# A change to a kernel

A Trainium2 kernel in raw Bass. Each change is traced through the code before it is run; then its result is given, and at the end why.

## The inputs

The reference program's inputs, by name, type and shape:

~~~text
x: float32 [8, 1024, 128]
adj: float32 [8, 1024, 1024]
L0_gnn_W_t: float32 [128, 128]
L0_gnn_b_t: float32 [128]
L0_gnn_W_h: float32 [128, 128]
L0_gnn_theta: float32 [128, 128]
L0_ffn_Wr: float32 [128, 8]
L0_ffn_W1s: float32 [128, 512]
L0_ffn_b1s: float32 [512]
L0_ffn_W2s: float32 [512, 128]
L0_ffn_b2s: float32 [128]
L0_ffn_W1p: float32 [8, 128, 512]
L0_ffn_b1p: float32 [8, 512]
L0_ffn_W2p: float32 [8, 512, 128]
L0_ffn_b2p: float32 [8, 128]
L1_gnn_W_lin: float32 [128, 128]
L1_gnn_b_lin: float32 [128]
L1_gnn_W_q: float32 [128, 128]
L1_gnn_W_k: float32 [128, 128]
L1_gnn_ln_g: float32 [128]
L1_gnn_ln_b: float32 [128]
L1_ffn_W_fx: float32 [512, 128]
L1_ffn_b_fx: float32 [512]
L1_ffn_W_x: float32 [512, 128]
L1_ffn_b_x: float32 [512]
L1_ffn_W_slice: float32 [64, 64]
L1_ffn_b_slice: float32 [64]
L1_ffn_temperature: float32 [1, 8, 1, 1]
L1_ffn_hy_in_w: float32 [1168, 512]
L1_ffn_hy_conv_w: float32 [640, 3]
L1_ffn_hy_conv_b: float32 [640]
L1_ffn_hy_dt_bias: float32 [8]
L1_ffn_hy_A_log: float32 [8]
L1_ffn_hy_D: float32 [8]
L1_ffn_hy_fcD_w: float32 [8, 512]
L1_ffn_hy_norm_w: float32 [512]
L1_ffn_hy_out_w: float32 [512, 512]
L1_ffn_out_w: float32 [128, 512]
L1_ffn_out_b: float32 [128]
~~~

## The kernel

This version passes the check below. Parts that the changes do not touch are left out, as marked.

~~~python
import concourse.bass as bass
from concourse import mybir
from contextlib import ExitStack
fp32 = mybir.dt.float32
fp32r = mybir.dt.float32r
ALU = mybir.AluOpType
ACT = mybir.ActivationFunctionType
AX = mybir.AxisListType
P = 128
B, N, D = 8, 1024, 128
T = N // P
HALF = 512
# ... lines 13 to 16 left out
GS = 512
G = 256
RT, ST = G // P, GS // P
# ... lines 20 to 22 left out
LEADING = 10
ROUTED = 2 * TOK // G + E_N - 1
# ... lines 25 to 29 left out
ROWS = E_N * CAP + E_N * G
NW, NR = 5, 9
i32, u32 = mybir.dt.int32, mybir.dt.uint32
class Chain:
    def __init__(self, eng, sem):
        self.eng, self.sem, self.base, self.n = eng, sem, 0, 0
    def at(self, base):
        self.base, self.n = base, 0
    def step(self, ins):
        ins.then_inc(self.sem, 1)
        self.n += 1
    def wait(self):
        self.eng.wait_ge(self.sem, self.base + self.n)
    def link(self, ins):
        self.step(ins)
        self.wait()
# ... lines 46 to 53 left out
def exists(i):
    return not isinstance(i, int) or i < B
def wait(eng, sem, value):
    if not isinstance(value, int) or value > 0:
        eng.wait_ge(sem, value)
def tiled(x):
    return x.rearrange("(t p) d -> p t d", p=P)
def transposes(pe, out, src, ident):
    last = []
    for t in range(T):
        mm = pe.transpose(out[:, t, :], src[:, t, :], ident[:, :])
        if t % 4 == 3:
            last.append(mm)
    return last
# ... lines 68 to 72 left out
        self.mean = [sb(f"mean{u}", [P, T]) for u in range(2)]
        self.ve = [sb(f"ve{u}", [P, T]) for u in range(2)]
        self.rstd = [sb(f"rstd{u}", [P, T]) for u in range(2)]
        self.var_ready, self.rstd_ready = sem("var_ready"), sem("rstd_ready")
        self.step = sem("norm_step")
    def stats(self, dve, x, i, u):
        chain = Chain(dve, self.step)
        chain.at(3 * i)
        st, sums = self.st, self.sums
        for t in range(T):
            ins = dve.bn_stats(st[:, t, :], x[:, t, :])
        chain.link(ins)
        dve.tensor_tensor(sums[:, :, :], st[:, :, 1:3], st[:, :, 4:6], ALU.add)
        chain.link(dve.tensor_tensor(self.dm[:, :], st[:, :, 1], st[:, :, 4], ALU.subtract))
        dve.tensor_scalar(self.mean[u][:, :], sums[:, :, 0], 0.5, None, ALU.mult)
        dve.scalar_tensor_tensor(out=self.dm2[:, :], in0=self.dm[:, :], scalar=0.25, in1=self.dm[:, :],
                                 op0=ALU.mult, op1=ALU.mult)
        chain.link(dve.tensor_scalar(self.var[:, :], sums[:, :, 1], 1.0 / D, LN_EPS, ALU.mult, ALU.add))
        dve.tensor_tensor(self.ve[u][:, :], self.var[:, :], self.dm2[:, :], ALU.add).then_inc(self.var_ready, 1)
    def power(self, pool, power, i, u):
        pool.wait_ge(self.var_ready, i + 1)
        pool.tensor_tensor(self.rstd[u][:, :], self.ve[u][:, :], power[:, 0:T], ALU.pow).then_inc(self.rstd_ready, 1)
    def apply(self, dve, x, xn, i, u):
        dve.wait_ge(self.rstd_ready, i + 1)
        for t in range(T):
            ins = dve.tensor_scalar(xn[:, t, :], x[:, t, :], self.mean[u][:, t:t + 1], self.rstd[u][:, t:t + 1],
                                    ALU.subtract, ALU.mult)
        return ins
# ... lines 101 to 112 left out
def front_stage(nc, x_in, x_mid, xT_all, sums, rows, ys, kept, adjT, W_t, b_t, W_h, theta, Wr, blobs, ident, results, x0, W3, next_w, gathered,
                done_sems):
    with ExitStack() as ctx:
        sb = lambda name, shape, dt=fp32: ctx.enter_context(nc.sbuf_tensor("a_" + name, shape, dt))
        ps = lambda name, shape: ctx.enter_context(nc.psum_tensor("a_" + name, shape, fp32))
        def sem(name):
            done_sems.append(ctx.enter_context(nc.semaphore("a_" + name)))
            return done_sems[-1]
        W = sb("W", [P, 3, D])
        bias = sb("bias", [P, D])
# ... lines 123 to 125 left out
        power = sb("power", [P, T])
# ... lines 127 to 130 left out
        first_i, first = sb("first_i", [P, E_N], i32), sb("first", [P, E_N])
        X = [sb(f"X{u}", [P, T, D]) for u in range(2)]
        R = [sb(f"R{u}", [P, T, D]) for u in range(2)]
        A = [sb(f"A{u}", [P, T * N]) for u in range(3)]
        xn, xnT = sb("xn", [P, T, D]), sb("xnT", [P, N])
# ... lines 136 to 138 left out
        shift = [sb(f"shift{k}", [P, T]) for k in range(2)]
# ... lines 140 to 143 left out
        O, E = sb("O", [P, T, D]), sb("E", [P, T, D])
        S = [[sb(f"S{u}{k}", [P, T, ROW]) for k in range(2)] for u in range(3)]
# ... lines 146 to 149 left out
        top = [sb(f"top{k}", [P, T]) for k in range(2)]
        best, gap, th = sb("best", [P, T]), sb("gap", [P, T]), sb("th", [P, T])
        both, upto, pos = sb("both", [P, E_N, T]), sb("upto", [P, E_N, T]), sb("pos", [P, E_N, T])
# ... lines 153 to 171 left out
        Y = [carve(0, (3 + u) * GS, [ST, D]) for u in range(3)]
# ... lines 173 to 179 left out
        TP = ps("TP", [P, T, P])
        DG = ps("DG", [P, N])
        FG = ps("FG", [P, 2, HALF])
        AG = ps("AG", [P, N])
        LG = FG[:, 0, 3 * D:3 * D + T * E_N].rearrange("p (t e) -> p t e", t=T)
# ... lines 185 to 189 left out
        w_loaded, consts = sem("w_loaded"), sem("consts")
        x_loaded = [sem(f"x_loaded{u}") for u in range(2)]
# ... lines 192 to 196 left out
        xn_ready, xnT_psum, xnT_ready = sem("xn_ready"), sem("xnT_psum"), sem("xnT_ready")
# ... lines 198 to 208 left out
        dve_step = sem("dve_step")
# ... lines 210 to 250 left out
            def load_x(i):
                wait(sp, xn_ready, i - 1)
                sp.dma_start(X[i % 2][:, :, :], tiled(x_in[i])).then_inc(x_loaded[i % 2], 16)
# ... lines 254 to 473 left out
            def logits(r):
                pe.wait_ge(x2T_ready, NH * r + NH)
                pe.wait_ge(H_ready, T * min(r + 3, B))
                for t in range(T):
                    mm = pe.matmul(LG[:, t, :], x2T[r % 2][:, t * P:(t + 1) * P], Wg[:, :], start=True, stop=True)
                mm.then_inc(logits_psum, 1)
# ... lines 480 to 593 left out
            def copy_xnT(i):
                for h in range(NH):
                    act.wait_ge(xnT_psum, NH * i + h + 1)
                    act.activation(xnT[:, half(h)], TP[:, 4 * h:4 * h + 4, :].rearrange("p t n -> p (t n)"),
                                   ACT.Copy).then_inc(xnT_ready, 1)
# ... lines 599 to 684 left out
        def _(dve):
# ... lines 686 to 693 left out
            def make_shift(n, k, i, done):
                dve.wait_ge(n.rstd_ready, i + 1)
                if i > 0:
                    if k == 0:
                        dve.wait_ge(xn_ready, i)
                    else:
                        dve.wait_ge(s_ready, 2 * i)
                dve.scalar_tensor_tensor(out=shift[k][:, :], in0=n.mean[i % 2][:, :], scalar=-1.0, in1=n.rstd[i % 2][:, :],
                                         op0=ALU.mult, op1=ALU.mult).then_inc(done, 1)
# ... lines 703 to 802 left out
            def read_y(g):
# ... lines 804 to 808 left out
                if is_routed(g):
# ... lines 810 to 812 left out
                    for t in range(RT):
                        ins = dve.tensor_scalar(Y[u][:, t, :], Y[u][:, t, :], rows_of(g)[:, t, D:D + 1], None, ALU.mult)
# ... lines 815 to 869 left out
HEADS, HD = 4, D // 4
# ... lines 871 to 874 left out
SIDE = {0: ("k1", 0), 1: ("q1", 0), 2: ("deg1", -1), 3: ("y0", -2), 5: ("y1", -2), 6: ("x0", 0), 7: ("x1", 0),
# ... lines 876 to 878 left out
def side_counts():
    order = [(what, 0) for what in ("xn0", "xn1", "q0", "k0")]
    for i in range(B + 2):
        for n in range(STEPS):
            what, shift = SIDE.get(n, (None, 0))
# ... lines 884 to 886 left out
def attention_gnn_stage(nc, x_in, ys, slots, kept, X, W, x_out, adjT, b_lin, ln_g, ln_b, ident, gathered,
                        done_sems):
    with ExitStack() as ctx:
        sb = lambda name, shape, dt=fp32: ctx.enter_context(nc.sbuf_tensor("c_" + name, shape, dt))
        ps = lambda name, shape: ctx.enter_context(nc.psum_tensor("c_" + name, shape, fp32))
        sem = lambda name: ctx.enter_context(nc.semaphore("c_" + name))
        bias, gain, shift = sb("bias", [P, D]), sb("gain", [P, D]), sb("shift", [P, D])
        ones = sb("ones", [P, HD])
        power = sb("power", [P, T * HEADS])
        AH = [sb(f"AH{r}", [P, HEADS, HALF]) for r in range(UNITS)]
        A = [sb(f"A{b}", [P, HALF]) for b in range(ADJ_BUFS)]
        Q, K = sb("Q", [P, N]), sb("K", [P, N])
        Y, R = sb("Y", [P, T, D]), sb("R", [P, T, D])
        Gt = [sb(f"G{k}", [P, T, D]) for k in range(2)]
        xnT, YT = sb("xnT", [P, N]), sb("YT", [P, N])
# ... lines 902 to 905 left out
        S = ps("S", [P, HEADS, HALF])
# ... lines 907 to 909 left out
        w_loaded, consts = sem("w_loaded"), sem("consts")
        x_loaded, r_loaded, stored = sem("x_loaded"), sem("r_loaded"), sem("stored")
        adj_loaded = [sem(f"adj_loaded{b}") for b in range(ADJ_BUFS)]
        norm_in = LayerNorm(lambda n, s: sb("i" + n, s), lambda n: sem("i" + n))
        norm_y = LayerNorm(lambda n, s: sb("y" + n, s), lambda n: sem("y" + n))
        pair_ready, x_ready, x_kept = sem("pair_ready"), sem("x_ready"), sem("x_kept")
        xn_ready = sem("xn_ready")
# ... lines 917 to 920 left out
        qk_ready, xs_ready = sem("qk_ready"), sem("xs_ready")
        y_psum, yT_ready, yg_ready = sem("y_psum"), sem("yT_ready"), sem("yg_ready")
        shifted, out_ready = sem("shifted"), sem("out_ready")
        dve_step = sem("dve_step")
        block = ctx.enter_context(nc.Block())
        full = side_counts()
        by_head = lambda a: a.rearrange("p t (h c) -> p t h c", h=HEADS)
        quarter = lambda a: a.rearrange("p (t n) -> p t n", n=P)
        flat = lambda a: a.rearrange("p t d -> p (t d)")
        row = lambda b: b.rearrange("(a n) -> a n", a=1).to_broadcast([P, D])
        cols = lambda half: slice(half * HALF, (half + 1) * HALF)
        tiles = lambda half: slice(half * 4, half * 4 + 4)
# ... lines 933 to 935 left out
        def _(sp):
# ... lines 937 to 944 left out
            def load_x(i):
                sp.wait_ge(side_full, full["xn1", i - 1])
                sp.dma_start(X[:, :, :], tiled(x_in[i])).then_inc(x_loaded, 16)
# ... lines 948 to 1100 left out
        def _(act):
            def copy_xnT(i, half):
                act.wait_ge(side_full, full[f"xn{half}", i])
                act.activation(xnT[:, cols(half)], M[:, :], ACT.Copy).then_inc(side_free, 1)
            def copy_qk(dst, i, name):
                act.wait_ge(side_full, full[name, i])
                act.activation(dst[:, cols(int(name[-1]))], M[:, :], ACT.Copy).then_inc(side_free, 1)
            def copy_Y(i, half):
                wait(act, side_full, full[f"y{half}", i - 1] if i > 0 else 0)
                act.wait_ge(y_psum, STEPS * i + T * half + T)
                act.activation(YT[:, cols(half)], YA[:, half, :], ACT.Copy).then_inc(yT_ready, 1)
            def copy_degrees(i, half):
# ... lines 1113 to 1117 left out
                act.activation(DS[:, :], DG[:, :], ACT.Copy).then_inc(ds_ready, 1)
            act.wait_ge(consts, 2)
# ... lines 1120 to 1124 left out
            for i in range(B + 2):
                for n in range(STEPS):
                    g = STEPS * i + n
                    if is_graph(i):
                        act.wait_ge(s_psum, g + 1)
                        wait(act, y_psum, g - UNITS + 1)
                        act.activation(AH[g % UNITS][:, :, :], S[:, :, :], ACT.Sigmoid, scale=HD ** -0.5).then_inc(att_ready, 1)
# ... lines 1132 to 1151 left out
        def _(dve):
            chain = Chain(dve, dve_step)
            dve.wait_ge(consts, 2)
# ... lines 1155 to 1160 left out
            def stats_x(i):
                dve.wait_ge(x_ready, i)
                norm_in.stats(dve, X, i - 1, (i - 1) % 2)
            def apply_x(i):
                dve.wait_ge(x_kept, 16 * i)
                norm_in.apply(dve, X, X, i - 1, (i - 1) % 2).then_inc(xn_ready, 1)
            def read_degrees(i, half):
                dve.wait_ge(side_full, full[f"deg{half}", i])
                found = M[:, :].rearrange("p (c h k) -> p c h k", c=4, h=HEADS)[:, :, :, 0]
                wait(dve, raw_ready, 2 * i + half - 1)
                dve.tensor_scalar(deg[:, tiles(half), :], found, 1.1754944e-38, None, ALU.max).then_inc(deg_ready, 1)
                dve.tensor_scalar(mask[:, tiles(half), :], found, 0.0, None, ALU.is_gt).then_inc(side_free, 1)
            def scale_X(i, half):
# ... lines 1174 to 1176 left out
                chain.link(dve.tensor_tensor(d[:, tiles(half), :], raw[:, tiles(half), :], mask[:, tiles(half), :], ALU.mult))
                if i > 0:
                    dve.wait_ge(y_psum, STEPS * (i - 1) + T + 4 * half + 4)
                dve.tensor_tensor(by_head(XT[:, tiles(half), :]), by_head(XR[:, tiles(half), :]),
                                  d[:, tiles(half), :].unsqueeze(3).to_broadcast([P, 4, HEADS, HD]),
                                  ALU.mult).then_inc(xs_ready, 1)
            def scale_Y(i, half):
                dve.wait_ge(side_full, full[f"y{half}", i])
                if half == 0:
                    wait(dve, stored, 16 * i)
                dve.tensor_tensor(by_head(Y[:, tiles(half), :]), by_head(quarter(M[:, :])),
                                  dis[i % 2][:, tiles(half), :].unsqueeze(3).to_broadcast([P, 4, HEADS, HD]),
                                  ALU.mult).then_inc(side_free, 1)
            def stats_y(i):
                dve.wait_ge(side_free, full["y1", i])
                norm_y.stats(dve, Y, i, i % 2)
            def gain_Y(i):
                for t in range(T):
                    ins = dve.scalar_tensor_tensor(out=Y[:, t, :], in0=Y[:, t, :], scalar=norm_y.mean[i % 2][:, t:t + 1],
                                                   in1=gain[:, :], op0=ALU.subtract, op1=ALU.mult)
                ins.then_inc(yg_ready, 1)
            def finish(i):
# ... lines 1199 to 1201 left out
                for t in range(T):
                    ins = dve.scalar_tensor_tensor(out=Y[:, t, :], in0=Y[:, t, :], scalar=norm_y.rstd[i % 2][:, t:t + 1],
                                                   in1=R[:, t, :], op0=ALU.mult, op1=ALU.add)
                ins.then_inc(out_ready, 1)
            def leak(a):
                return dve.scalar_tensor_tensor(out=a, in0=a, scalar=0.01, in1=a, op0=ALU.mult, op1=ALU.max)
            def leak_qk(dst, i, name):
                dve.wait_ge(side_free, full[name, i])
                leak(dst[:, cols(int(name[-1]))]).then_inc(qk_ready, 1)
            def make_X(i, half):
                if i == 0:
                    dve.wait_ge(w_loaded, 48)
                dve.wait_ge(side_full, full[f"x{half}", i])
                wait(dve, xs_ready, 2 * i)
                dve.tensor_tensor(XR[:, tiles(half), :], quarter(M[:, :]), bias[:, :].unsqueeze(1).to_broadcast([P, 4, D]),
                                  ALU.add).then_inc(side_free, 1)
                dve.wait_ge(side_free, full[f"x{half}", i])
                chain.step(leak(flat(XR[:, tiles(half), :])))
# ... lines 1220 to 1243 left out
                    if n == (6 if i == 0 else 4) and is_graph(i + 1):
                        apply_x(i + 1)
                    if n == 5 and is_graph(i - 2):
                        stats_y(i - 2)
                    if n == 8 and is_graph(i - 2):
                        gain_Y(i - 2)
                    if n == 9 and is_graph(i - 2):
                        finish(i - 2)
                    if n == 12 and is_graph(i + 1):
                        leak_qk(Q, i + 1, "q0")
                    if n == 14 and is_graph(i + 1):
                        leak_qk(K, i + 1, "k0")
                    if n == 15 and is_graph(i):
                        scale_X(i, 0)
SH, SP_, G_N = 8, 64, 64
INNER = SH * SP_
KT = INNER // P
NS = 64
CONV_K = 3
IN_PROJ = 2 * INNER + 2 * NS + 2 * SH
LAG = 4
SW_BUFS = 6
def slicing_stage(nc, x_in, W_x, b_xT, W_sliceT, b_slice, temperature, W_fxT, b_fx, ident, SWT, ST, scratch):
    with ExitStack() as ctx:
# ... lines 1268 to 1545 stand in the diff
def hydra_stage(nc, in_wT, conv_w, conv_b, dt_bias, A_log, Dp, fcD_wT, norm_w, hy_out_wT, out_wT, dA_rows, ident, ST, M):
    with ExitStack() as ctx:
        sb = lambda name, shape, dt=fp32: ctx.enter_context(nc.sbuf_tensor("h_" + name, shape, dt))
        sem = lambda name: ctx.enter_context(nc.semaphore("h_" + name))
        inw = sb("inw", [P, KT * IN_PROJ])
        in_w = inw[:, :].rearrange("p (k j) -> p k j", k=KT)
        outw = sb("outw", [P, KT, INNER])
        foldw = sb("foldw", [P, KT, D])
        cw, cb = sb("cw", [P, KT, CONV_K]), sb("cb", [P, KT])
        cwn, cbn = sb("cwn", [NS, 2, CONV_K]), sb("cbn", [NS, 2])
        fcD, Dc, nw = sb("fcD", [P, KT, SH]), sb("Dc", [P, KT]), sb("nw", [P, KT])
        dtb, A = sb("dtb", [DTS, 1]), sb("A", [DTS, 1])
        power, ones = sb("power", [P, B]), sb("ones", [P, P])
        diag = sb("diag", [P, G_N])
        XC = sb("XC", [P, KT, ROWS_ALL])
        Z = sb("Z", [P, KT, ROWS_ALL])
        BC = sb("BC", [NS, 2, ROWS_ALL])
        TH = [sb(f"TH{u}", [P, ROWS_ALL]) for u in range(2)]
        dts = TH[1][0:DTS, :]
        m2, rstd = sb("m2", [P, B]), sb("rstd", [P, B])
        tmp = [M[0:DTS, k * ROWS_ALL:(k + 1) * ROWS_ALL] for k in range(6)]
        dA = tmp[5]
        decay = M[:, :].rearrange("p (j b l) -> p j b l", j=DTS, b=BP)
        mix = M[:, 0:SH * BP * G_N].rearrange("p (h b l) -> p h b l", h=SH, b=BP)
        reach = inw[:, 0:DTS * BP * G_N].rearrange("p (j b l) -> p j b l", j=DTS, b=BP)
        OT = inw[:, 0:KT * ROWS_ALL].rearrange("p (k r) -> p k r", k=KT)
        xtok = ST[:, :, :, :].rearrange("p k b g -> p (k b g)").rearrange("p (b c) -> p b c", b=BP)
        YN = ST[:, :, :, :].rearrange("p k b g -> p k (b g)")
# ... lines 1574 to 1578 left out
        dve_step = sem("dve_step")
# ... lines 1580 to 1586 left out
        LOADS = 15
        POOL_CONST, POOL_ENDS, POOL_RSTD = 2, 4, 5
        @block.sync
        def _(sp):
            def load(dst, src):
                sp.dma_start(dst, src).then_inc(loaded, 16)
# ... lines 1593 to 1595 left out
            load(cw[:, :, :], conv_w[0:INNER, :].rearrange("(k p) t -> p k t", p=P))
            load(cwn[:, :, :], conv_w[INNER:INNER + 2 * NS, :].rearrange("(k p) t -> p k t", p=NS))
            load(cb[:, :], conv_b[:, 0:KT])
            load(cbn[:, :], conv_b[0:NS, KT:KT + 2])
            for h in range(2):
                load(dtb[h * SH:(h + 1) * SH, :], col(dt_bias))
                load(A[h * SH:(h + 1) * SH, :], col(A_log))
# ... lines 1603 to 1605 left out
            for dst, src in ((outw, hy_out_wT), (foldw, out_wT)):
                sp.dma_start(dst[:, :, :], src.rearrange("(k p) j -> p k j", p=P)).then_inc(later, 16)
# ... lines 1608 to 1612 left out
            for q in range(2):
                sp.dma_start(decay[q * G_N:(q + 1) * G_N, :, :, :],
                             by_pair[q:q + 1, :, :, :].to_broadcast([G_N, DTS, BP, G_N])).then_inc(decay_loaded, 16)
        @block.gpsimd
        def _(pool):
            pool.memset(power[:, :], -0.5).then_inc(pool_done, 1)
            pool.memset(ones[:, :], 1.0).then_inc(pool_done, 1)
            pool.wait_ge(decay_loaded, 32)
            pool.memset(decay[:, 0:SH, :, 0:1], 0.0).then_inc(pool_done, 1)
            pool.memset(decay[:, SH:DTS, :, G_N - 1:G_N], 0.0).then_inc(pool_done, 1)
            pool.wait_ge(dve_done, DVE_VAR)
            pool.tensor_tensor(rstd[:, :], m2[:, :], power[:, :], ALU.pow).then_inc(pool_done, 1)
        @block.tensor
        def _(pe):
            pe.wait_ge(loaded, 16 * LOADS)
# ... lines 1628 to 1632 left out
            for k in range(KT):
                project(K_[k][:, :], INNER + k * P, P)
            project(K_[4][0:NS, :], 2 * INNER, NS)
            project(K_[5][0:NS, :], 2 * INNER + NS, NS)
            project(K_[6][0:DTS, :], 2 * INNER + 2 * NS, DTS)
            for k, bank in enumerate((7, 0, 1, 2)):
# ... lines 1639 to 1642 left out
            for b in range(BP):
                if b >= 2:
                    pe.wait_ge(act_done, ACT_XTOK + b - 2)
                for k in range(KT):
                    mm = pe.transpose(K_[5 + b % 2][:, k * P:(k + 1) * P], XC[:, k, b * P:(b + 1) * P], ident[:, :])
                mm.then_inc(pe_done, 1)
            pe.wait_ge(dve_done, DVE_C)
            for b in range(B):
                cols = slice(b * G_N, (b + 1) * G_N)
                q = b % 2 * G_N
                mm = pe.matmul(K_[4][q:q + G_N, b // 2 * G_N:(b // 2 + 1) * G_N], BC[:, 0, cols], BC[:, 1, cols],
# ... lines 1654 to 1669 left out
            for k in range(KT):
                for q in range(2):
                    h = 2 * k + q
                    for b in range(B):
                        part = slice(b % 2 * G_N, (b % 2 + 1) * G_N)
                        at = (k % 2 * BP + b // 2) * G_N
# ... lines 1676 to 1690 left out
            for b in range(B):
                bank = (4 + b) % 8
                for k in range(KT):
                    for q in range(2):
                        part = slice(q * SP_, (q + 1) * SP_)
# ... lines 1696 to 1699 left out
        def _(act):
            act.wait_ge(loaded, 16 * LOADS)
            def tanh_half(out, src):
                act.activation(out, src, ACT.Tanh, scale=0.5).then_inc(act_done, 1)
            act.activation(A[:, :], A[:, :], ACT.Exp).then_inc(act_done, 1)
# ... lines 1705 to 1714 left out
            act.activation(tmp[1], tmp[1], ACT.Exp, scale=-1.0).then_inc(act_done, 1)
# ... lines 1716 to 1734 left out
            for b in range(B):
                act.wait_ge(pe_done, PE_M + b)
                act.activation(M[:, b * KT * D:(b + 1) * KT * D], K_[(4 + b) % 8][:, :], ACT.Copy,
                               scale=rstd[:, b:b + 1]).then_inc(act_done, 1)
            act.wait_ge(act_done, ACT_M + B - 1)
        @block.vector
        def _(dve):
            chain = Chain(dve, dve_step)
# ... lines 1743 to 1747 left out
            for w in (cw[:, :, :], cb[:, :], cwn[:, :, :], cbn[:, :]):
                ins = dve.tensor_scalar(w, w, 0.5, None, ALU.mult)
# ... lines 1750 to 1792 left out
            for lo, step in ((0, 1), (half, -1)):
                r, d = inw[:, lo:lo + half], M[:, lo:lo + half]
                ins = dve.tensor_tensor_scan(r[:, ::step], d[:, ::step], r[:, ::step], 0.0, ALU.mult, ALU.add)
            link(ins)
            dve.wait_ge(pe_done, PE_G)
            for j in range(DTS):
                ins = dve.tensor_tensor(reach[:, j, :, :], reach[:, j, :, :],
# ... lines 1800 to 1807 left out
            for k, bank in enumerate((7, 0, 1, 2)):
                link(dve.scalar_tensor_tensor(out=XC[:, k, :], in0=K_[bank][:, :], scalar=Dc[:, k:k + 1], in1=XC[:, k, :],
                                              op0=ALU.add, op1=ALU.mult))
                for odd in range(2):
                    part = XC[:, k, :].rearrange("p (b q l) -> p b q l", b=BP, q=2)[:, :, odd, :]
                    y = K_[3 + k // 2 * 2 + odd][:, k % 2 * BP * G_N:(k % 2 + 1) * BP * G_N]
                    ins = dve.tensor_tensor(part, y.rearrange("p (b l) -> p b l", b=BP), part, ALU.add)
# ... lines 1815 to 1822 left out
def deslicing_stage(nc, x_in, x_out, out_b, SWT, M):
    with ExitStack() as ctx:
        sb = lambda name, shape, dt=fp32: ctx.enter_context(nc.sbuf_tensor("o_" + name, shape, dt))
        sem = lambda name: ctx.enter_context(nc.semaphore("o_" + name))
        bias = sb("bias", [P, D])
        R = [sb(f"R{u}", [P, T, D]) for u in range(2)]
# ... lines 1829 to 1834 left out
        def _(sp):
# ... lines 1836 to 1838 left out
            def body(i, u, first, last):
                sp.wait_ge(summed, 2 * i + 2)
                sp.dma_start(tiled(x_out[i]), R[u][:, :, :]).then_inc(stored, 16)
                if exists(i + 2):
                    sp.wait_ge(stored, 16 * i + 16)
                    load(i + 2, u)
# ... lines 1845 to 1860 left out
        def _(dve):
            def body(i, u, first, last):
                dve.wait_ge(r_loaded[u], 8 * (i - u) + (32, 16)[u])
                dve.tensor_tensor(R[u][:, :, :], R[u][:, :, :], bias[:, :].unsqueeze(1).to_broadcast([P, T, D]),
                                  ALU.add).then_inc(summed, 1)
                dve.wait_ge(out_psum, i + 1)
                dve.wait_ge(summed, 2 * i + 1)
                dve.tensor_tensor(R[u][:, :, :], R[u][:, :, :], OUT[u][:, :, :], ALU.add).then_inc(summed, 1)
            over_batches(dve, body)
def graph_transformer(nc, x, adjT, g0_W_t, g0_b_t, g0_W_h, g0_theta, Wr, expert_blobs,
# ... lines 1871 to 1882 left out
    with ExitStack() as ctx:
        ident = ctx.enter_context(nc.sbuf_tensor("ident", [P, P], fp32))
# ... lines 1885 to 1896 left out
        ST = ctx.enter_context(nc.sbuf_tensor("ST", [P, KT, B, G_N], fp32))
# ... lines 1898 to 1926 left out
def kernel(**inputs):
# ... lines 1928 to 1933 left out
    for i, a in enumerate(laid_out({name: _np.asarray(v) for name, v in inputs.items()})):
        a = _np.ascontiguousarray(a)
        arrays[f"in_{i}_dram"] = a
        args.append(nc.dram_tensor(f"in_{i}_dram", a.shape, _mybir.dt.from_np(a.dtype), kind="ExternalInput").ap())
# ... lines 1938 to 1941 left out
~~~

## The check

Each version is built for the chip and then run in the instruction-level simulator with its race detector on. The run must end, and the outputs must be finite and agree with the reference within bounds. A version can fail by a data race, a semaphore race, a deadlock, NaN or inf, wrong values, a read of memory that it has not written, or a refusal by the build. The simulator fills memory that was never written with NaN and refuses most reads of bytes that still belong to an earlier tile.

## Change 1, to the kernel above

~~~diff
--- before.py
+++ after.py
@@ -1268,278 +1268,271 @@
         sb = lambda name, shape, dt=fp32: ctx.enter_context(nc.sbuf_tensor("s_" + name, shape, dt))
         ps = lambda name, shape: ctx.enter_context(nc.psum_tensor("s_" + name, shape, fp32))
         sem = lambda name: ctx.enter_context(nc.semaphore("s_" + name))
-        wx = scratch[0:SP_, 0:SH * P].rearrange("c (h d) -> c h d", h=SH)
-        bx = scratch[0:SP_, SH * P:2 * SH * P].rearrange("c (h d) -> c h d", h=SH)
-        bxc, wsl = sb("bxc", [SP_, SH]), sb("wsl", [SP_, G_N])
-        bsl, temp = sb("bsl", [P, G_N]), sb("temp", [P, SH])
-        Wc, bias = sb("Wc", [P, INNER]), sb("bias", [P, INNER])
-        wfx, bfx = sb("wfx", [P, INNER]), sb("bfx", [1, INNER])
+        LAST = D - 1
+        wx = scratch[0:SP_ + 1, 0:SH * P].rearrange("c (h d) -> c h d", h=SH)
+        wlast = scratch[:, SH * P:SH * P + INNER]
+        bxc, wsl = sb("bxc", [SP_, SH]), sb("wsl", [SP_ + 1, G_N])
+        temp = sb("temp", [P, SH])
+        Wc, wfx = sb("Wc", [P, INNER]), sb("wfx", [P, INNER])
         power = sb("power", [P, T])
         X = ST[:, 0:KT // 2, :, :].rearrange("p k b g -> p (k b g)").rearrange("p (t d) -> p t d", t=T)
-        xn = [sb(f"xn{u}", [P, T, D + 1]) for u in range(2)]
+        xn = [sb(f"xn{u}", [P, T, D]) for u in range(2)]
         xnT = [sb(f"xnT{u}", [P, N]) for u in range(2)]
         SW = [sb(f"SW{k}", [P, SH, G_N]) for k in range(SW_BUFS)]
         top = [sb(f"top{u}", [P, SH]) for u in range(2)]
         total, inv = sb("total", [P, SH]), [sb(f"inv{u}", [P, SH]) for u in range(2)]
         sn = sb("sn", [P, KT])
-        xs = ST[:, KT // 2:KT, :, :].rearrange("p k b g -> p (k b g)")[:, 0:KT * (D + 1)].rearrange("p (k d) -> p k d", k=KT)
-        snT = sb("snT", [1, KT, B, P])
+        xs = ST[:, KT // 2:KT, :, :].rearrange("p k b g -> p (k b g)")[:, 0:KT * D].rearrange("p (k d) -> p k d", k=KT)
         XST = scratch[:, 0:KT * B * P].rearrange("p (k b j) -> p k b j", k=KT, b=B)
-        shift = [sb(f"shift{u}", [P, T]) for u in range(2)]
         TP = ps("TP", [P, T, P])
         LG = [ps(f"LG{u}", [P, INNER]) for u in range(2)]
-        XS = ps("XS", [P, KT, 256])
+        XS = [ps(f"XS{u}", [P, KT, D]) for u in range(2)]
         SP_T = [ps(f"SPT{u}", [P, KT, P]) for u in range(2)]
-        shift_ready = sem("shift_ready")
         w_loaded, consts, x_loaded = sem("w_loaded"), sem("consts"), sem("x_loaded")
         norm_in = LayerNorm(sb, sem)
         xn_ready, xnT_psum, xnT_ready = sem("xn_ready"), sem("xnT_psum"), sem("xnT_ready")
-        lg_psum, lg_read, centred = sem("lg_psum"), sem("lg_read"), sem("centred")
+        folded, fold_psum, Wc_ready, wfx_ready = sem("folded"), sem("fold_psum"), sem("Wc_ready"), sem("wfx_ready")
+        lg_psum, lg_out, centred = sem("lg_psum"), sem("lg_out"), sem("centred")
+        temp_ready = sem("temp_ready")
         top_ready, exp_ready, inv_ready, sw_ready = sem("top_ready"), sem("exp_ready"), sem("inv_ready"), sem("sw_ready")
         sw_used, swT_ready = sem("sw_used"), sem("swT_ready")
         xs_ready, xsT_psum, xsT_ready, st_psum, st_ready = (
             sem("xs_ready"), sem("xsT_psum"), sem("xsT_ready"), sem("st_psum"), sem("st_ready"))
         dve_step = sem("dve_step")
         block = ctx.enter_context(nc.Block())
-        LOADS = 7
-        SETUP_STEPS = 4
-        def over_graphs(body):
-            for i in range(B):
-                body(i, i % 2, i == 0, i == B - 1)
+        LOADS = 8
+        CONSTS = 6
+        st_banks = [TP[:, 0:4, :], TP[:, 4:8, :], XS[0][:, :, :], XS[1][:, :, :]]
         @block.sync
         def _(sp):
             row = lambda b, parts: b.rearrange("(a n) -> a n", a=1).to_broadcast([parts, b.shape[0]])
-            sp.dma_start(wx, W_x.rearrange("(h c) d -> c h d", c=SP_)).then_inc(w_loaded, 16)
+            def load_x(i):
+                if i > 0:
+                    sp.wait_ge(xn_ready, 2 * i)
+                sp.dma_start(X[:, :, :], tiled(x_in[i])).then_inc(x_loaded, 16)
+            sp.dma_start(wx[0:SP_, :, :], W_x.rearrange("(h c) d -> c h d", c=SP_)).then_inc(w_loaded, 16)
+            load_x(0)
             sp.dma_start(bxc[:, :], b_xT).then_inc(w_loaded, 16)
-            sp.dma_start(wsl[:, :], W_sliceT).then_inc(w_loaded, 16)
-            sp.dma_start(bsl[:, :], row(b_slice, P)).then_inc(w_loaded, 16)
+            sp.dma_start(wsl[0:SP_, :], W_sliceT).then_inc(w_loaded, 16)
+            sp.dma_start(wsl[SP_:SP_ + 1, :], row(b_slice, 1)).then_inc(w_loaded, 16)
             sp.dma_start(temp[:, :], row(temperature.rearrange("a h b c -> (a h b c)"), P)).then_inc(w_loaded, 16)
-            sp.dma_start(wfx[:, :], W_fxT).then_inc(w_loaded, 16)
-            sp.dma_start(bfx[:, :], row(b_fx, 1)).then_inc(w_loaded, 16)
-            def load_x(i):
-                wait(sp, xn_ready, T * i)
-                sp.dma_start(X[:, :, :], tiled(x_in[i])).then_inc(x_loaded, 16)
-            for i in range(B):
+            sp.dma_start(wfx[0:LAST, :], W_fxT[0:LAST, :]).then_inc(w_loaded, 16)
+            sp.dma_start(wfx[LAST:P, :], row(b_fx, 1)).then_inc(w_loaded, 16)
+            sp.dma_start(wlast[0:LAST, :], W_fxT[LAST:P, :].to_broadcast([LAST, INNER])).then_inc(w_loaded, 16)
+            for i in range(1, B):
                 load_x(i)
         @block.gpsimd
         def _(pool):
             pool.memset(power[:, :], -0.5).then_inc(consts, 1)
-            pool.memset(top[0][:, :], -1.0)
+            pool.memset(top[0][:, :], -1.0).then_inc(consts, 1)
             for u in range(2):
-                pool.memset(xn[u][:, :, D:D + 1], 1.0).then_inc(consts, 1)
+                pool.memset(xn[u][:, :, LAST:D], 1.0).then_inc(consts, 1)
+            pool.wait_ge(consts, 4)
+            pool.memset(wx[SP_:SP_ + 1, :, 0:LAST], 0.0).then_inc(consts, 1)
+            pool.memset(wx[SP_:SP_ + 1, :, LAST:P], 1.0).then_inc(consts, 1)
+            pool.wait_ge(consts, CONSTS)
+            norm_in.power(pool, power, 0, 0)
             pool.wait_ge(dve_step, 2)
-            pool.wait_ge(consts, 3)
-            pool.tensor_tensor(temp[:, :], temp[:, :], top[0][:, :], ALU.pow).then_inc(consts, 1)
-            norm_in.power(pool, power, 0, 0)
+            pool.tensor_tensor(temp[:, :], temp[:, :], top[0][:, :], ALU.pow).then_inc(temp_ready, 1)
             def centre(i, t):
-                k = (T * i + t) % SW_BUFS
-                pool.wait_ge(top_ready, T * i + t + 1)
+                n = T * i + t
+                k = n % SW_BUFS
+                pool.wait_ge(top_ready, n + 1)
                 pool.tensor_tensor(SW[k][:, :, :], SW[k][:, :, :], top[t % 2][:, :].unsqueeze(2).to_broadcast([P, SH, G_N]),
                                    ALU.subtract).then_inc(centred, 1)
             def scale(i, t):
-                k = (T * i + t) % SW_BUFS
-                pool.wait_ge(inv_ready, T * i + t + 1)
+                n = T * i + t
+                k = n % SW_BUFS
+                pool.wait_ge(inv_ready, n + 1)
                 pool.tensor_tensor(SW[k][:, :, :], SW[k][:, :, :], inv[t % 2][:, :].unsqueeze(2).to_broadcast([P, SH, G_N]),
                                    ALU.mult).then_inc(sw_ready, 1)
-            def body(i, u, first, last):
+            for i in range(B):
                 for t in range(T):
                     centre(i, t)
-                    if t == 0:
-                        if not first:
-                            scale(i - 1, T - 1)
-                    else:
+                    if t > 0:
                         scale(i, t - 1)
-                    if t == 1 and not last:
-                        norm_in.power(pool, power, i + 1, 1 - u)
-                if last:
-                    scale(i, T - 1)
-            over_graphs(body)
+                    elif i > 0:
+                        scale(i - 1, T - 1)
+                    if t == 2 and i + 1 < B:
+                        norm_in.power(pool, power, i + 1, (i + 1) % 2)
+            scale(B - 1, T - 1)
         @block.tensor
         def _(pe):
-            pe.wait_ge(w_loaded, 16 * LOADS)
-            pe.wait_ge(consts, 3)
-            for h in range(SH):
-                pe.matmul(LG[0][:, h * G_N:(h + 1) * G_N], wx[:, h, :], wsl[:, :], start=True, stop=True)
-            pe.wait_ge(dve_step, 1)
-            for h in range(SH):
-                mm = pe.matmul(LG[1][:, h * G_N:(h + 1) * G_N], bx[:, h, :], wsl[:, :], start=True, stop=True)
-            mm.then_inc(lg_psum, 1)
-            def xn_transposes(i, u):
-                pe.wait_ge(xn_ready, T * i + T)
-                wait(pe, xsT_ready, i - 1)
-                transposes(pe, TP, xn[u][:, :, 0:D], ident)[-1].then_inc(xnT_psum, 1)
-            def logits(i, u, t):
+            def fold():
+                pe.wait_ge(w_loaded, 16 * LOADS)
+                pe.wait_ge(consts, CONSTS)
+                pe.wait_ge(folded, 1)
+                for h in range(SH):
+                    mm = pe.matmul(LG[0][:, h * G_N:(h + 1) * G_N], wx[:, h, :], wsl[:, :], start=True, stop=True)
+                mm.then_inc(fold_psum, 1)
+            def xn_transposes(i):
+                pe.wait_ge(xn_ready, 2 * i + 2)
+                if i >= 2:
+                    pe.wait_ge(xsT_ready, i - 1)
+                transposes(pe, TP, xn[i % 2], ident)[-1].then_inc(xnT_psum, 1)
+            def logits(i, t):
+                n = T * i + t
                 if t == 0:
                     pe.wait_ge(xnT_ready, i + 1)
-                if t >= 2:
-                    pe.wait_ge(lg_read, T * i + t)
-                else:
-                    pe.wait_ge(lg_read, T * i + t) if not isinstance(i, int) or i > 0 else pe.wait_ge(lg_read, 1)
-                pe.matmul(LG[t % 2][:, :], xnT[u][:, t * P:(t + 1) * P], Wc[:, :], start=True, stop=True).then_inc(lg_psum, 1)
-            def use(i, u, t, first=False):
+                if n == 0:
+                    pe.wait_ge(Wc_ready, 1)
+                if n >= 2:
+                    pe.wait_ge(lg_out, n - 1)
+                pe.matmul(LG[t % 2][:, :], xnT[i % 2][:, t * P:(t + 1) * P], Wc[:, :], start=True, stop=True).then_inc(lg_psum, 1)
+            def use(i, t):
                 n = T * i + t
                 pe.wait_ge(sw_ready, n + 1)
-                if t == 0:
-                    wait(pe, xs_ready, i)
-                flat = SW[(T * i + t) % SW_BUFS][:, :, :].rearrange("p h g -> p (h g)")
+                if t == 0 and i >= 2:
+                    pe.wait_ge(xs_ready, i - 1)
+                flat = SW[n % SW_BUFS][:, :, :].rearrange("p h g -> p (h g)")
                 for k in range(KT):
-                    pe.matmul(XS[:, k, 0:D + 1], flat[:, k * P:(k + 1) * P], xn[u][:, t, :], start=(t == 0 and k % 2 == 0),
-                              stop=(t == T - 1 and k % 2 == 1))
-                wait(pe, swT_ready, n - 1)
+                    pe.matmul(XS[i % 2][:, k, :], flat[:, k * P:(k + 1) * P], xn[i % 2][:, t, :], start=(t == 0 and k == 0),
+                              stop=(t == T - 1 and k == KT - 1))
+                if n >= 2:
+                    pe.wait_ge(swT_ready, n - 1)
                 for k in range(KT):
                     mm = pe.transpose(SP_T[t % 2][:, k, :], flat[:, k * P:(k + 1) * P], ident[:, :])
                 mm.then_inc(sw_used, 1)
             def xs_transposes(i):
                 pe.wait_ge(xs_ready, i + 1)
-                if exists(i + 1):
-                    pe.wait_ge(xnT_ready, i + 2)
+                pe.wait_ge(xnT_ready, min(i + 2, B))
                 for k in range(KT):
-                    pe.transpose(TP[:, k, :], xs[:, k, 0:D], ident[:, :])
-                for k in range(KT):
-                    mm = pe.transpose(TP[0:1, KT + k, :], xs[:, k, D:D + 1], ident[:, :])
+                    mm = pe.transpose(TP[:, k, :], xs[:, k, :], ident[:, :])
                 mm.then_inc(xsT_psum, 1)
             def slice_tokens():
                 pe.wait_ge(xsT_ready, B)
+                pe.wait_ge(wfx_ready, 1)
                 for k in range(KT):
-                    outs = []
+                    out = st_banks[k].rearrange("p a n -> p (a n)")
                     for q in range(2):
-                        out = (TP[:, 0:4, :], TP[:, 4:8, :], XS[:, 0:2, :], XS[:, 2:4, :])[k].rearrange("p a n -> p (a n)")
-                        outs.append(out[q * SP_:(q + 1) * SP_, :].rearrange("p (b g) -> p b g", b=B))
-                    for q, out in enumerate(outs):
                         heads, cols = slice((2 * k + q) * SP_, (2 * k + q + 1) * SP_), slice(q * G_N, (q + 1) * G_N)
-                        pe.matmul(out, wfx[:, heads], XST[:, k, :, cols], start=True, stop=False)
-                    for q, out in enumerate(outs):
-                        heads, cols = slice((2 * k + q) * SP_, (2 * k + q + 1) * SP_), slice(q * G_N, (q + 1) * G_N)
-                        mm = pe.matmul(out, bfx[:, heads], snT[:, k, :, cols], start=False, stop=True)
+                        mm = pe.matmul(out[q * SP_:(q + 1) * SP_, :].rearrange("p (b g) -> p b g", b=B), wfx[:, heads],
+                                       XST[:, k, :, cols], start=True, stop=True)
                     mm.then_inc(st_psum, 1)
-            def body(i, u, first, last):
+            fold()
+            xn_transposes(0)
+            for i in range(B):
                 for t in range(T):
-                    logits(i, u, t)
+                    logits(i, t)
                     if t >= LAG:
-                        use(i, u, t - LAG)
-                    elif not first:
-                        use(i - 1, 1 - u, t - LAG + T)
-                    if t == 4 and not first:
+                        use(i, t - LAG)
+                    elif i > 0:
+                        use(i - 1, t - LAG + T)
+                    if t == 5 and i > 0:
                         xs_transposes(i - 1)
-                    if t == 6 and not last:
-                        xn_transposes(i + 1, 1 - u)
-                if last:
-                    for t in range(T - LAG, T):
-                        use(i, u, t)
-                    xs_transposes(i)
-                    slice_tokens()
-            xn_transposes(0, 0)
-            over_graphs(body)
+                    if t == 6 and i + 1 < B:
+                        xn_transposes(i + 1)
+            for t in range(T - LAG, T):
+                use(B - 1, t)
+            xs_transposes(B - 1)
+            slice_tokens()
         @block.scalar
         def _(act):
-            def copy_xnT(i, u):
+            def copy_xnT(i):
                 act.wait_ge(xnT_psum, i + 1)
-                act.activation(xnT[u][:, :], TP[:, :, :].rearrange("p t n -> p (t n)"), ACT.Copy).then_inc(xnT_ready, 1)
+                act.activation(xnT[i % 2][:, :], TP[:, :, :].rearrange("p t n -> p (t n)"), ACT.Copy).then_inc(xnT_ready, 1)
+            def copy_logits(n):
+                act.wait_ge(lg_psum, n + 1)
+                if n >= SW_BUFS:
+                    act.wait_ge(sw_used, n + 1 - SW_BUFS)
+                act.activation(SW[n % SW_BUFS][:, :, :], LG[n % 2][:, :].rearrange("p (h g) -> p h g", h=SH),
+                               ACT.Copy).then_inc(lg_out, 1)
             def copy_swT(i, t):
                 act.wait_ge(sw_used, T * i + t + 1)
                 act.activation(SWT[:, i, t, :, :], SP_T[t % 2][:, :, :], ACT.Copy).then_inc(swT_ready, 1)
             def copy_xsT(i):
                 act.wait_ge(xsT_psum, i + 1)
-                act.activation(XST[:, :, i, :], TP[:, 0:KT, :], ACT.Copy)
-                act.activation(snT[:, :, i, :], TP[0:1, KT:2 * KT, :], ACT.Copy).then_inc(xsT_ready, 1)
+                act.activation(XST[:, :, i, :], TP[:, 0:KT, :], ACT.Copy).then_inc(xsT_ready, 1)
             def copy_st(k):
                 act.wait_ge(st_psum, k + 1)
-                src = (TP[:, 0:4, :], TP[:, 4:8, :], XS[:, 0:2, :], XS[:, 2:4, :])[k].rearrange("p a n -> p (a n)")
-                act.activation(ST[:, k, :, :], src.rearrange("p (b g) -> p b g", b=B), ACT.Copy).then_inc(st_ready, 1)
-            def exponent(i, t):
-                act.wait_ge(centred, T * i + t + 1)
-                act.activation(SW[(T * i + t) % SW_BUFS][:, :, :], SW[(T * i + t) % SW_BUFS][:, :, :], ACT.Exp).then_inc(exp_ready, 1)
-            def apply(i, u, tiles):
-                act.wait_ge(shift_ready, i + 1)
-                for t in tiles:
-                    act.activation(xn[u][:, t, 0:D], X[:, t, :], ACT.Identity, bias=shift[u][:, t:t + 1],
-                                   scale=norm_in.rstd[u][:, t:t + 1]).then_inc(xn_ready, 1)
-            def body(i, u, first, last):
+                act.activation(ST[:, k, :, :], st_banks[k].rearrange("p a n -> p (a n)").rearrange("p (b g) -> p b g", b=B),
+                               ACT.Copy).then_inc(st_ready, 1)
+            def exponent(n):
+                act.wait_ge(centred, n + 1)
+                act.activation(SW[n % SW_BUFS][:, :, :], SW[n % SW_BUFS][:, :, :], ACT.Exp).then_inc(exp_ready, 1)
+            copy_xnT(0)
+            for i in range(B):
                 for t in range(T):
-                    exponent(i, t)
+                    n = T * i + t
+                    copy_logits(n)
+                    if n > 0:
+                        exponent(n - 1)
                     if t >= LAG:
                         copy_swT(i, t - LAG)
-                    elif not first:
+                    elif i > 0:
                         copy_swT(i - 1, t - LAG + T)
-                    if t == 4 and not first:
+                    if t == 5 and i > 0:
                         copy_xsT(i - 1)
-                    if t in (3, 4, 5) and not last:
-                        apply(i + 1, 1 - u, ((0, 1, 2), (3, 4, 5), (6, 7))[t - 3])
-                    if t == 6 and not last:
-                        copy_xnT(i + 1, 1 - u)
-                if last:
-                    for t in range(T - LAG, T):
-                        copy_swT(i, t)
-                    copy_xsT(i)
-                    for k in range(KT):
-                        copy_st(k)
-            apply(0, 0, range(T))
-            copy_xnT(0, 0)
-            over_graphs(body)
+                    if t == 6 and i + 1 < B:
+                        copy_xnT(i + 1)
+            exponent(T * B - 1)
+            for t in range(T - LAG, T):
+                copy_swT(B - 1, t)
+            copy_xsT(B - 1)
+            for k in range(KT):
+                copy_st(k)
         @block.vector
         def _(dve):
-            def norm_x(i, u):
+            by_head = lambda a: a.rearrange("p (h g) -> p h g", h=SH)
+            chain = Chain(dve, dve_step)
+            def norm_x(i):
                 dve.wait_ge(x_loaded, 16 * i + 16)
-                norm_in.stats(dve, X, i, u)
-            def make_shift(i, u):
+                norm_in.stats(dve, X, i, i % 2)
+            def apply(i, part):
                 dve.wait_ge(norm_in.rstd_ready, i + 1)
-                dve.scalar_tensor_tensor(out=shift[u][:, :], in0=norm_in.mean[u][:, :], scalar=-1.0, in1=norm_in.rstd[u][:, :],
-                                         op0=ALU.mult, op1=ALU.mult).then_inc(shift_ready, 1)
-            chain = Chain(dve, dve_step)
-            dve.wait_ge(w_loaded, 16 * LOADS)
-            chain.link(dve.tensor_copy(bx, bxc[:, :].unsqueeze(2).to_broadcast([SP_, SH, P])))
-            chain.link(dve.tensor_scalar(temp[:, :], temp[:, :], 1e-6, None, ALU.max))
-            norm_x(0, 0)
-            make_shift(0, 0)
-            dve.wait_ge(consts, 4)
-            dve.wait_ge(lg_psum, 1)
-            by_head = lambda a: a.rearrange("p (h g) -> p h g", h=SH)
-            over_slices = temp[:, :].unsqueeze(2).to_broadcast([P, SH, G_N])
-            dve.tensor_tensor(by_head(Wc[:, :]), by_head(LG[0][:, :]), over_slices, ALU.mult)
-            chain.link(dve.tensor_tensor(by_head(bias[:, :]), by_head(LG[1][:, :]),
-                                         bsl[:, :].unsqueeze(1).to_broadcast([P, SH, G_N]), ALU.add))
-            chain.link(dve.tensor_tensor(by_head(bias[:, :]), by_head(bias[:, :]), over_slices, ALU.mult))
-            dve.sem_inc(lg_read, 1)
-            def lift(i, t):
-                n, k = T * i + t, (T * i + t) % SW_BUFS
-                dve.wait_ge(lg_psum, n + 2)
-                wait(dve, sw_used, n + 1 - SW_BUFS)
-                dve.tensor_tensor(SW[k][:, :, :], by_head(LG[t % 2][:, :]), by_head(bias[:, :]), ALU.add).then_inc(lg_read, 1)
-                dve.wait_ge(lg_read, n + 2)
-                wait(dve, centred, n - 1)
-                dve.tensor_reduce(top[t % 2][:, :], SW[k][:, :, :], AX.X, ALU.max).then_inc(top_ready, 1)
-            def invert(i, t):
-                n, k = T * i + t, (T * i + t) % SW_BUFS
+                u = i % 2
+                for t in part:
+                    ins = dve.tensor_scalar(xn[u][:, t, 0:LAST], X[:, t, 0:LAST], norm_in.mean[u][:, t:t + 1],
+                                            norm_in.rstd[u][:, t:t + 1], ALU.subtract, ALU.mult)
+                ins.then_inc(xn_ready, 1)
+            def lift(n):
+                dve.wait_ge(lg_out, n + 1)
+                if n >= 2:
+                    dve.wait_ge(centred, n - 1)
+                dve.tensor_reduce(top[n % 2][:, :], SW[n % SW_BUFS][:, :, :], AX.X, ALU.max).then_inc(top_ready, 1)
+            def invert(n):
                 dve.wait_ge(exp_ready, n + 1)
-                wait(dve, inv_ready, n)
-                chain.link(dve.tensor_reduce(total[:, :], SW[k][:, :, :], AX.X, ALU.add))
-                wait(dve, sw_ready, n - 1)
-                dve.reciprocal(inv[t % 2][:, :], total[:, :]).then_inc(inv_ready, 1)
+                if n > 0:
+                    dve.wait_ge(inv_ready, n)
+                chain.link(dve.tensor_reduce(total[:, :], SW[n % SW_BUFS][:, :, :], AX.X, ALU.add))
+                if n >= 2:
+                    dve.wait_ge(sw_ready, n - 1)
+                dve.reciprocal(inv[n % 2][:, :], total[:, :]).then_inc(inv_ready, 1)
             def slice_sums(i):
                 dve.wait_ge(sw_used, T * i + T)
-                wait(dve, xsT_psum, i)
-                chain.link(dve.tensor_scalar(sn[:, :], XS[:, :, D], 1e-5, None, ALU.add))
+                if i > 0:
+                    dve.wait_ge(xsT_psum, i)
+                chain.link(dve.tensor_scalar(sn[:, :], XS[i % 2][:, :, LAST], 1e-5, None, ALU.add))
                 chain.link(dve.reciprocal(sn[:, :], sn[:, :]))
-                dve.tensor_tensor(xs[:, :, :], XS[:, :, 0:D + 1], sn[:, :].unsqueeze(2).to_broadcast([P, KT, D + 1]),
+                dve.tensor_tensor(xs[:, :, :], XS[i % 2][:, :, :], sn[:, :].unsqueeze(2).to_broadcast([P, KT, D]),
                                   ALU.mult).then_inc(xs_ready, 1)
-            def body(i, u, first, last):
-                chain.at(SETUP_STEPS if first else T * i + 2 * (i - 1) - 1 + SETUP_STEPS)
+            dve.wait_ge(w_loaded, 16 * LOADS)
+            chain.link(dve.tensor_tensor(wx[0:SP_, :, 0:LAST], wx[0:SP_, :, 0:LAST],
+                                         wx[0:SP_, :, LAST:P].to_broadcast([SP_, SH, LAST]), ALU.subtract))
+            chain.link(dve.tensor_scalar(temp[:, :], temp[:, :], 1e-6, None, ALU.max))
+            dve.tensor_copy(wx[0:SP_, :, LAST], bxc[:, :]).then_inc(folded, 1)
+            norm_x(0)
+            dve.tensor_tensor(wfx[0:LAST, :], wfx[0:LAST, :], wlast[0:LAST, :], ALU.subtract).then_inc(wfx_ready, 1)
+            apply(0, range(4))
+            apply(0, range(4, T))
+            dve.wait_ge(temp_ready, 1)
+            dve.wait_ge(fold_psum, 1)
+            dve.tensor_tensor(by_head(Wc[:, :]), by_head(LG[0][:, :]), temp[:, :].unsqueeze(2).to_broadcast([P, SH, G_N]),
+                              ALU.mult).then_inc(Wc_ready, 1)
+            for i in range(B):
                 for t in range(T):
-                    lift(i, t)
-                    if t == LAG - 1 and not first:
+                    n = T * i + t
+                    if t == LAG and i > 0:
                         slice_sums(i - 1)
-                    if t > 0:
-                        invert(i, t - 1)
-                    elif not first:
-                        invert(i - 1, T - 1)
-                    if t == 1 and not last:
-                        norm_x(i + 1, 1 - u)
-                    if t == 3 and not last:
-                        make_shift(i + 1, 1 - u)
-                if last:
-                    invert(i, T - 1)
-                    slice_sums(i)
-            over_graphs(body)
+                    lift(n)
+                    if n > 0:
+                        invert(n - 1)
+                    if t == 1 and i + 1 < B:
+                        norm_x(i + 1)
+                    if t in (4, 5) and i + 1 < B:
+                        apply(i + 1, range(4 * (t - 4), 4 * (t - 4) + 4))
+            invert(T * B - 1)
+            slice_sums(B - 1)
 ROWS_ALL = B * G_N
 BP = B // 2
 DTS = 2 * SH
~~~

### Trace

1. Hunks, in order.
- Buffers: `wx` becomes `scratch[0:65, 0:1024]` and `wlast` becomes `scratch[:, 1024:1536]`. `bx`, `bsl`, `bias`, `bfx`, `snT` and `shift` go. `wsl` gets 65 rows, `xn` loses its 129th column and `xs` is [4,128].
- PSUM: `XS` becomes two one-bank tensors. `TP` has 2 banks, `LG` 2, `SP_T` 2.
- Semaphores: `folded`, `fold_psum`, `Wc_ready`, `wfx_ready`, `lg_out` and `temp_ready` are new. `xn_ready` counts 2 per graph.
- sync: 8 loads, with `load_x(0)` early. gpsimd: two memsets of row 64 of `wx`, and power moves to t=2.
- tensor: one `fold()`, and `slice_tokens` without the bias matmul. scalar: `copy_logits` is new and `apply` leaves. vector: fold arithmetic, `apply`, and `lift` as a bare reduce.

2. Is the algebra the same? Normalised rows sum to zero over D, so xn[127] is minus the sum of the rest. `wx[.., 0:LAST] - wx[.., LAST]` removes that column, and column 127 of `xn` is memset to 1.0. Column 127 of `wx` becomes `bxc`, and row 64 is 0 for d<127 and 1 at d=127, against `wsl` row 64 = `b_slice`. Row 127 of Wc is therefore bx·wsl + b_slice, the old bias, and both are multiplied by 1/temp. `wfx` does likewise, with `b_fx` in row 127. XS column 127 is the sum of slice weights, so `xs[..,127]` is S/(S+1e-5), the old factor on `bfx`. The values agree to rounding.

3. Setup. `w_loaded` increments: wx, bxc, wsl, wsl row, temp, wfx, wfx row, wlast = 8 = `LOADS`. `consts`: power, top, xn×2, wx×2 = 6 = `CONSTS`. On Vector the subtract is linked before `tensor_copy(wx[0:SP_, :, LAST], ...)` overwrites the column it read, so that overwrite is ordered. The temp clip makes `dve_step` 2, which Pool awaits. Pool first runs `power(0)`, needing `var_ready` 1 from `norm_x(0)`, which Vector reaches without Pool. `temp_ready` follows, and Vector awaits it only before Wc. No cycle.

4. Are the new operands legal? The memset starts at partition 64 and covers one partition. The fold matmul contracts 65 partitions from 0 into 64 columns of one bank. Subtracts run on partitions 0:64 and 0:127 with both inputs starting at partition 0. `wfx[LAST:P, :]` at partition 127 is written only by DMA. Eight `start=True` matmuls in `LG[0]` clear bits but not data, and none accumulates, so earlier columns survive.

5. Could `XST` overwrite `wx` or `wlast` too early? Both lie inside its columns 0:4096. `copy_xsT(0)` waits `xsT_psum` 1, from a transpose that waited `xs_ready` 1. That increment comes from Vector long after its `wfx` subtract, and the transpose follows the fold on PE. The Trainium skill's PSUM page calls Vector and Scalar queues strict FIFO and says matmuls complete in program order. It warns that same-engine reads after writes still need a wait; here only late overwrites rest on order, and waited, linked instructions stand between. Closed.

6. `xn`, `X`, `mean`, `rstd`. `apply` adds one per half, so graph i ends at 2i+2, which PE awaits. `load_x(i)` waits 2i, so X is reloaded after `apply(i-1)`. `apply(i+1)` at t=4 rewrites `xn[(i+1)%2]`, last read by `use(i-1, 7)`. At t=4 Vector has just run `slice_sums(i-1)`, which waits `sw_used` 8i. For i=1: `sw_used` 8 covers all of graph 0. For i=0 the buffer is first used, and Pool's memset of column 127 precedes `rstd_ready`. Closed.

7. Logits. n=0: `LG[0]` holds the fold result, and `Wc_ready` 1 guards it. n=1: `LG[1]` is fresh. n=2 waits `lg_out` 1, meaning copy 0 read the bank. n=63 waits 62, copy 61. `copy_logits(6)` waits `sw_used` 1 before rewriting `SW[0]`; n=63 waits 58, the use of n=57, also slot 3. `lift(n)` waits `lg_out` n+1, and `centred` n-1 before reusing `top`. `top[0]`, the -1 exponent, was read before `temp_ready`. Then centre, exponent, reduce, scale and use each wait n+1 on the previous step.

8. `XS`. Bank i%2: at t=0, k=0 starts and clears the bank; k=1..3 find bits clear and overwrite; later t accumulate. One start is right now that all four k share one bank. `use(2,0)` waits `xs_ready` 1, so `slice_sums(0)` has read bank 0. `xs` itself is rewritten only after `xsT_psum` i.

9. `TP`. `xn_transposes(1)` at graph 0, t=6, has no `xsT_ready` wait, but PE passed `xnT_ready` 1 in `logits(0,0)`. `xn_transposes(i+1)` waits `xsT_ready` i, that is `copy_xsT(i-1)`. `xs_transposes(i)` waits `xnT_ready` i+2, capped at 8.
Does `xs_transposes(7)` overwrite TP while `copy_xsT(6)` reads it? No `xn_transposes` intervenes and neither direct wait names `xsT_ready`. PE's `use(7,7)`, n=63, waits `swT_ready` 62, which is `copy_swT(7,5)`. Scalar issues that after `copy_xsT(6)` at t=5, and the queue is FIFO. The read is finished by then if in-order completion holds, as it does for strict FIFO with each op's output serialised. That link is indirect, yet many later Scalar operations lie between. Closed.

10. Deadlock, step n in the steady state. PE `logits(n)` needs copy n-2; `use(n-4)` needs scale n-4, which needs exponent n-4, issued on Scalar at step n-3. Pool reaches that scale after centre n-3, from lift n-3. Scalar's `copy_swT(n-4)` needs PE step n, which does not need Scalar step n. Vector at t=4 waits for use(i-1,7), PE step 8i+3. At t=5 PE waits `xs_ready` from Vector t=4. At t=6 `xn_transposes` needs both halves of `apply` from t=4,5, which need power from Pool t=2, which needs `norm_x` at Vector t=1. Every edge goes back in time. The tail: exponent 63, invert 63, scale 63, use 63, `slice_sums(7)`, transposes, copy. No cycle.

11. The Vector chain. `at` is gone, so base is 0 and n runs on: 2 after setup, 1 per invert, 2 per `slice_sums`, ending at 82. All increments come from Vector in order, and each wait equals the running total.

12. `slice_tokens`. The four banks TP×2, XS[0], XS[1] are last read by Scalar's `copy_xsT(7)` and `copy_xnT(7)` and by `slice_sums(6)` and `slice_sums(7)`, all before `xsT_ready` 8. The two halves q write partitions 0:64 and 64:128, distinct quadrants, so their starts do not interfere. `copy_st` writes ST over X and `xs`; X was last read before graph 7's transposes, and `xs` before `xsT_psum` 8. PSUM totals 2+2+2+2 = 8 banks, and SBUF shrinks.

13. No fault was found. The riskiest access is the last `xs_transposes(7)` into TP, closed by `pe.wait_ge(swT_ready, n - 1)` at n=63. The overlay of `wx`/`wlast` under `XST` is next, closed through `xs_ready`. The forecast is a pass.

Verdict before the run: it passes the check (chance of passing: 90 in 100).

### Result

The version passed the check. It also gave the right result on a Trainium2 chip.

## Why change 1 passed

A near version failed with a data race:

~~~text
RaceCondition: Serialization hazard (Pool instruction with Q7 core 4 writing SBUF partitions 64-79 then Pool instruction with Q7 core 0 writing SBUF partitions 64-79): the earlier instruction is Pool instruction #357 and engine Pool is only synchronized with Pool instructions through #356 when the current instruction issues; two Q7 cores both reading, or both writing, the same 16 SBUF partitions at the same time can corrupt data and hang the Pool engine (seen on trn2 hardware). Make the Pool engine wait for the earlier instruction's completion before it issues the current one.
Earlier instruction:
[cut]
~~~

From that version to this one (the hunks that bear on the fault; 5 others are left out):

~~~diff
--- before.py
+++ after.py
@@ -1325,10 +1325,11 @@
         def _(pool):
             pool.memset(power[:, :], -0.5).then_inc(consts, 1)
+            pool.memset(top[0][:, :], -1.0).then_inc(consts, 1)
+            for u in range(2):
+                pool.memset(xn[u][:, :, LAST:D], 1.0).then_inc(consts, 1)
+            pool.wait_ge(consts, 4)
             pool.memset(wx[SP_:SP_ + 1, :, 0:LAST], 0.0).then_inc(consts, 1)
             pool.memset(wx[SP_:SP_ + 1, :, LAST:P], 1.0).then_inc(consts, 1)
-            for u in range(2):
-                pool.memset(xn[u][:, :, LAST:D], 1.0).then_inc(consts, 1)
-            pool.memset(top[0][:, :], -1.0).then_inc(consts, 1)
-            pool.wait_ge(consts, CONSTS + 1)
+            pool.wait_ge(consts, CONSTS)
             norm_in.power(pool, power, 0, 0)
             pool.wait_ge(dve_step, 2)
~~~

The easiest place to break was the Pool setup. `pool.memset(wx[SP_:SP_ + 1, :, 0:LAST], 0.0)` starts at partition 64, while its Pool neighbours start at 0. Q7 cores are counted from the operand's start partition (a settled fact), so core 0 writes partition 64 here, and core 4 covers 64-79 in every start-0 memset.

The message gives the deciding rule: two cores writing the same 16 partitions need a completion wait between the instructions. The GPSIMD page agrees that consecutive Pool instructions are no barrier between cores.

In the near version the `wx` memset followed `pool.memset(power[:, :], -0.5)` with no wait. Core 4 first and core 0 second fits that pair, and in these lines no other start-0 memset comes before the `wx` memsets. The `xn` memsets right after `wx` formed the reverse overlap, also unguarded (not run).

This version puts all four start-0 memsets first. `pool.wait_ge(consts, 4)` then equals all four increments, so they are complete before `wx` is touched. The two `wx` memsets both use core 0. `pool.wait_ge(consts, CONSTS)`, 6 of 6, stands before the start-0 pow in `norm_in.power`.

The trace in hindsight. The outcome was forecast, but the deciding risk was not closed. Step 3 counted `consts` to 6 without citing `pool.wait_ge(consts, 4)`. Step 4 noted that the memset "starts at partition 64" and did not compare it with its Pool neighbours. Step 13 ranked the `TP` overwrite as riskiest, a different access from the one the near run exposes.

One attribution is false. Step 5 makes the PSUM page the source of the warning that same-engine reads after writes still need a wait; that warning stands on the Trainium skill's VectorE page. Its conclusion is not affected. The recounts hold: 8 loads, `dve_step` ending at 2 + 64 + 16 = 82, and slot 3 for both n=57 and n=63.

Step 9 rested on an inference from Scalar's FIFO queue to in-order completion. The race detector raised nothing there, and the chip result was right, which does not prove that order in general.

To carry over. When a change adds a Pool instruction whose operand starts at a nonzero partition, map Q7 cores from that start, and check for a completion wait or an explicit drain between it and every Pool instruction that, through another core, reads the same 16 partitions that it reads or writes the same 16 that it writes.
